# A change to a kernel

A Trainium2 kernel in raw Bass. Each change is traced through the code before it is run; then its result is given, and at the end why.

## The inputs

The reference program's inputs, by name, type and shape:

~~~text
x: float32 [1, 256, 256, 128]
L0_conv_mask: float32 [1, 256, 256]
L0_conv_ln_w: float32 [128]
L0_conv_ln_b: float32 [128]
L0_conv_w_tri: float32 [128, 4]
L0_conv_w_q: float32 [128, 128]
L0_conv_w_k: float32 [128, 128]
L0_conv_w_v: float32 [128, 128]
L0_conv_w_g: float32 [128, 128]
L0_conv_b_g: float32 [128]
L0_conv_w_o: float32 [128, 128]
L0_conv_b_o: float32 [128]
L1_conv_in_proj_w: float32 [512, 128]
L1_conv_conv_w: float32 [256, 1, 3, 3]
L1_conv_conv_b: float32 [256]
L1_conv_x_proj_w: float32 [4, 40, 256]
L1_conv_dt_projs_w: float32 [4, 256, 8]
L1_conv_dt_projs_b: float32 [4, 256]
L1_conv_A_logs: float32 [1024, 16]
L1_conv_Ds: float32 [1024]
L1_conv_ln_w: float32 [256]
L1_conv_ln_b: float32 [256]
L1_conv_out_proj_w: float32 [128, 256]
~~~

## The kernel

This version passes the check below. Parts that the changes do not touch are left out, as marked.

~~~python
import math
from contextlib import ExitStack
import concourse.bass as bass
from concourse import mybir
P = 128
ALU = mybir.AluOpType
ACT = mybir.ActivationFunctionType
F32 = mybir.dt.float32
BF16 = mybir.dt.bfloat16
def wait(eng, sem, value):
    if not (isinstance(value, int) and value <= 0):
        eng.wait_ge(sem, value)
def turns(n, h, more=0):
    return (n - h) * 8 + 16 * more
def layer0(nc, T, N):
    HD, NH = 32, 4
    NT = N // P
    x_rows = T["x"][0]
    xnT = nc.dram_tensor("l0_xnT", [N // 2, P, 2 * N], F32, kind="Internal").ap()
    trid = nc.dram_tensor("l0_tri", [NH, N, N], F32, kind="Internal").ap()
    maskd = nc.dram_tensor("l0_mask", [3, N, N], BF16, kind="Internal").ap()
    with ExitStack() as ctx:
        def sb(name, shape, dt=F32):
            return ctx.enter_context(nc.sbuf_tensor(name, shape, dt))
        ident0 = sb("ident0", [P, P])
# ... lines 26 to 33 left out
        held1 = sb("held1", [P, 10])
        mean_w = sb("mean_w", [P, P])
        with ExitStack() as c:
# ... lines 37 to 50 left out
            with nc.Block() as block:
                @block.sync
                def _(sp):
                    for k in range(CH):
                        wait(sp, s_red, k - 1)
                        sp.dma_start(xin[:, k % 2].rearrange("p t c -> p (t c)"), xv[:, k]).then_inc(s_x[k % 2], 16)
                        if k == 0:
                            sp.dma_start(ident0[:], T["ident"]).then_inc(s_w, 16)
# ... lines 59 to 62 left out
                def _(dve):
# ... lines 64 to 79 left out
                    nc.vector.tensor_tensor(dev[:], dev[:], dev[:], ALU.mult).then_inc(s_v, 1)
                    dve.wait_ge(s_v, 3)
                    nc.vector.tensor_tensor(dev[:], dev[:], mvg[:, :, 1], ALU.add).then_inc(s_v, 1)
# ... lines 83 to 93 left out
                def _(act):
                    act.wait_ge(s_p, 2)
                    nc.scalar.activation(std[:], ps[:, 1, 0:32], ACT.Sqrt, bias=eps0[:]).then_inc(s_s, 1)
        with ExitStack() as c:
            W2 = 2 * NT
            NP = N // 2
            BUFS = 4
            xt = c.enter_context(nc.sbuf_tensor("xt", [P, BUFS, W2, P], F32))
            xh = c.enter_context(nc.sbuf_tensor("xh", [P, BUFS, W2, P], F32))
# ... lines 103 to 106 left out
            tr = c.enter_context(nc.sbuf_tensor("tr", [NH, BUFS, W2 * P], F32))
            wtri = c.enter_context(nc.sbuf_tensor("wtri", [P, NH], F32))
            mk = c.enter_context(nc.sbuf_tensor("mk", [P, NT, N], F32))
            mk1 = c.enter_context(nc.sbuf_tensor("mk1", [P, NT, N], F32))
            mb = c.enter_context(nc.sbuf_tensor("mb", [P, 3, NT, N], BF16))
            pt = c.enter_context(nc.psum_tensor("pt", [P, 2, 512], F32))
            pb = c.enter_context(nc.psum_tensor("pb", [NH, 2, 512], F32))
# ... lines 114 to 128 left out
            def pairs(eng, turn):
                every = ("new", "mid", "end")
                turn(0, 0, ("new",))
                turn(1, 1, ("new", "mid"))
                for t in range(2, 2 * BUFS):
                    turn(t, t % BUFS, every)
                with eng.Fori(2, NP // BUFS - 1) as i:
                    for h in range(BUFS):
                        turn(BUFS * i + h, h, every)
                for t in range(NP - BUFS, NP):
                    turn(t, t % BUFS, every)
                turn(NP, 0, ("mid", "end"))
                turn(NP + 1, 1, ("end",))
            def dmas(n, h, more=0):
                return (n - h) * 16 // BUFS + 16 * more if isinstance(n, int) else (n - h) * (16 // BUFS) + 16 * more
            with nc.Block() as block:
                @block.sync
                def _(sp):
                    sp.dma_start(wtri[:], T["w_tri"], allow_slow_non_contiguous=True).then_inc(s_w, 16)
                    sp.dma_start(mk[:], T["mask"][0].rearrange("(a p) n -> p a n", p=P)).then_inc(s_w, 16)
                    def load(n, h):
                        wait(sp, s_gn, n * 2 - 7)
                        src = x_rows[bass.ds(2 * n, 2)] if not isinstance(n, int) else x_rows[2 * n:2 * n + 2]
                        sp.dma_start(xt[:, h], src.rearrange("r (a p) c -> p (r a) c", p=P)).then_inc(s_x[h], 16)
                    def store_xn(n, h):
                        sp.wait_ge(s_xo, n + 1)
                        sp.dma_start(xnT[n] if isinstance(n, int) else xnT[bass.ds(n, 1)].rearrange("o p t -> (o p) t"), xo[:, h]).then_inc(s_so[h], 16)
                    def store_bias(n, h):
                        sp.wait_ge(s_tr, n + 1)
                        dst = trid[:, bass.ds(2 * n, 2), :] if not isinstance(n, int) else trid[:, 2 * n:2 * n + 2, :]
                        sp.dma_start(dst, tr[:, h].rearrange("h (r n) -> h r n", r=2)).then_inc(s_st[h], 16)
                    def turn(t, h, stages):
                        if not (isinstance(t, int) and t + 2 >= NP):
                            load(t + 2, (h + 2) % BUFS)
                        if "mid" in stages:
                            store_xn(t - 1, (h - 1) % BUFS)
                        if "end" in stages:
                            store_bias(t - 2, (h - 2) % BUFS)
                    load(0, 0)
                    load(1, 1)
                    pairs(sp, turn)
# ... lines 170 to 177 left out
                def _(pool):
                    def turn(n, h, stages):
                        if "new" not in stages:
                            return
                        pool.wait_ge(s_x[h], dmas(n, h, 1))
                        wait(pool, s_t, n - 3)
                        nc.gpsimd.tensor_tensor(xh[:, h], xt[:, h], gmx[:].unsqueeze(1).to_broadcast([P, W2, P]), ALU.subtract).then_inc(s_gn, 1)
                        pool.wait_ge(s_gn, n * 2 + 1)
                        nc.gpsimd.tensor_tensor(xh[:, h], xh[:, h], grx[:].unsqueeze(1).to_broadcast([P, W2, P]), ALU.mult).then_inc(s_gn, 1)
                    pairs(pool, turn)
                @block.vector
                def _(dve):
                    dve.wait_ge(s_w, 32)
                    nc.vector.tensor_scalar(mk[:], mk[:], 1.0, -1e9, ALU.subtract, ALU.mult).then_inc(s_m, 1)
# ... lines 192 to 201 left out
                    def turn(t, h, stages):
                        m = (h - 1) % BUFS
                        if "new" in stages:
                            dve.wait_ge(s_gn, t * 2 + 2)
                            for a in range(W2):
                                last = nc.vector.bn_stats(bs[:, h, a], xh[:, h, a])
                            last.then_inc(s_bn, 1)
                        if "mid" in stages:
                            dve.wait_ge(s_sd, t)
                            nc.vector.reciprocal(sd[:, m], sd[:, m]).then_inc(s_rc, 1)
                        if "new" in stages:
                            dve.wait_ge(s_bn, t * 2 + 1)
                            nc.vector.memset(held0[:], 0.0)
                            for a in range(W2):
                                last = nc.vector.bn_aggr(mv0[:, h, a], bs[:, h, a])
                            last.then_inc(s_bn, 1)
                        if "mid" in stages:
                            dve.wait_ge(s_rc, t)
                            for a in range(W2):
                                last = nc.vector.tensor_scalar(xh[:, m, a], xh[:, m, a], mv0[:, m, a, 0:1], sd[:, m, a:a + 1],
                                                               ALU.subtract, ALU.mult)
                            last.then_inc(s_ln, 1)
                    pairs(dve, turn)
                @block.scalar
                def _(act):
                    def turn(t, h, stages):
                        if "new" in stages:
                            act.wait_ge(s_bn, t * 2 + 2)
                            nc.scalar.activation(sd[:, h], mv0[:, h, :, 1], ACT.Sqrt, bias=eps0[:]).then_inc(s_sd, 1)
                        if "end" in stages:
                            n, e = t - 2, (h - 2) % BUFS
                            act.wait_ge(s_b, n + 1)
                            wait(act, s_st[e], dmas(n, e))
                            nc.scalar.mul(tr[:, e], pb[:, h % 2], -1.0).then_inc(s_tr, 1)
                        if "mid" in stages:
                            n, m = t - 1, (h - 1) % BUFS
                            act.wait_ge(s_t, n + 1)
                            wait(act, s_so[m], dmas(n, m))
                            nc.scalar.activation(xo[:, m], pt[:, m % 2], ACT.Identity, bias=lb[:], scale=lw[:]).then_inc(s_xo, 1)
                    pairs(act, turn)
                @block.tensor
                def _(pe):
                    pe.wait_ge(s_w, 32)
                    def turn(t, h, stages):
                        if "end" in stages:
                            pe.wait_ge(s_xo, t - 1)
                            wait(pe, s_tr, t - 3)
                            pe.matmul(pb[:, h % 2], wtri[:], xo[:, (h - 2) % BUFS], start=True, stop=True).then_inc(s_b, 1)
                        if "mid" in stages:
                            m = (h - 1) % BUFS
                            pe.wait_ge(s_ln, t)
                            wait(pe, s_xo, t - 2)
                            for a in range(W2):
                                mm = pe.transpose(pt[:, m % 2, a * P:(a + 1) * P], xh[:, m, a], ident0[:])
                            mm.then_inc(s_t, 1)
                    pairs(pe, turn)
        with ExitStack() as c:
            def sc(name, shape, dt=F32):
                return c.enter_context(nc.sbuf_tensor(name, shape, dt))
            def sem(name):
                return c.enter_context(nc.semaphore(name))
            tri = sc("tri", [P, NT, NH, N])
            wqk = sc("wqk", [P, 2, P])
            wvg = sc("wvg", [P, 2, P])
            wo0 = sc("wo0", [P, P])
            bg = sc("bg", [P, P])
            bo = sc("bo", [P, 1])
            grp = sc("grp", [P, P])
            ones3 = sc("ones3", [P, P], BF16)
            xn = sc("xn", [P, 2, N])
            xr = sc("xr", [P, 2, NT, P])
            mrow = sc("mrow", [P, 2, N], BF16)
            qk = sc("qk", [P, 2, 2, N])
            vv = sc("vv", [P, 2, NT, P])
            ge = sc("ge", [P, 2, NT, P])
            ss = sc("ss", [P, 2, NH, NT, N])
            nmx = sc("nmx", [P, 2, NH, NT])
            pT = sc("pT", [P, NH, NT, N])
            den = sc("den", [P, NT, NH, HD])
            se = sc("se", [P, 2, NT, NH])
            rse = sc("rse", [P, NT, NH])
            fT = sc("fT", [P, N])
            goT = sc("goT", [P, 2, N])
            xo1 = sc("xo1", [P, 2, N])
            stats = sc("stats", [P, N, 6])
# ... lines 287 to 293 stand in the diff
            s_sc = sem("s_scC")
            s_tf = sem("s_tfC")
            s_tv = sem("s_tvC")
            s_ta = sem("s_taC")
            s_gt = sem("s_gtC")
            s_gs = sem("s_gsC")
            s_fc = sem("s_fcC")
            s_xf = sem("s_xfC")
            s_xe = sem("s_xeC")
            s_qe = sem("s_qeC")
            s_ve = sem("s_veC")
            s_ge = sem("s_geC")
            s_sm = sem("s_smC")
            s_ex = sem("s_exC")
            s_dn = sem("s_dnC")
# ... lines 309 to 321 stand in the diff
            with nc.Block() as block:
                @block.sync
                def _(sp):
                    for k, name in enumerate(("w_q", "w_k")):
                        sp.dma_start(wqk[:, k], T[name]).then_inc(s_w, 16)
                    for k, name in enumerate(("w_v", "w_g")):
                        sp.dma_start(wvg[:, k], T[name]).then_inc(s_w, 16)
                    sp.dma_start(wo0[:], T["w_o"]).then_inc(s_w, 16)
                    sp.dma_start(bg[:], T["b_g"].partition_broadcast(P)).then_inc(s_w, 16)
                    sp.dma_start(bo[:], T["b_o"].rearrange("(p o) -> p o", o=1)).then_inc(s_w, 16)
# ... lines 332 to 347 stand in the diff
                        if "new" in stages:
                            sp.dma_start(xr[:, h], x_rows[bass.ds(r, 1)].rearrange("o (a p) c -> p (o a) c", p=P)).then_inc(s_xr[h], 16)
                    all_rows(sp, turn)
                    for h in range(2):
                        sp.wait_ge(s_out[h], 8 * N)
                @block.tensor
# ... lines 354 to 393 stand in the diff
                                pe.matmul(banks[:, 2 + d, a * N:(a + 1) * N], qk[rows_d, h, 0, a * P:(a + 1) * P], qk[rows_d, h, 1, :],
                                          start=True, stop=False)
                            for d in range(NH):
                                mm = pe.matmul(banks[:, 2 + d, a * N:(a + 1) * N], ones3[HD * d:HD * d + 3], mrow[HD * d:HD * d + 3, h],
# ... lines 398 to 430 stand in the diff
                    pe.wait_ge(s_f, 4)
                    pe.matmul(ps_qk[:, 4:5], grp[:], dv[:], start=True, stop=True).then_inc(s_fp, 1)
# ... lines 433 to 466 stand in the diff
                @block.vector
                def _(dve):
                    nc.vector.memset(ones3[:], 1.0).then_inc(s_ini, 1)
                    dve.wait_ge(s_w, 16 * 8)
                    dve.wait_ge(s_tri, 16 * NT)
                    def factors(r, h):
                        dve.wait_ge(s_ex, r * NH + NH)
                        nc.vector.reciprocal(rse[:], se[:, h]).then_inc(s_dn, 1)
                        dve.wait_ge(s_ge, r + 1)
                        wait(dve, s_gt, r)
                        dve.wait_ge(s_dn, r * 2 + 1)
                        nc.vector.scalar_tensor_tensor(out=den[:].rearrange("p a h d -> p (a h) d"),
                                                       in0=ge[:, h].rearrange("p a (h d) -> p (a h) d", h=NH), scalar=1.0,
                                                       in1=rse[:].rearrange("p a h -> p (a h)").unsqueeze(2).to_broadcast([P, NT * NH, HD]),
                                                       op0=ALU.add, op1=ALU.mult).then_inc(s_dn, 1)
                    def gated(r, h):
# ... lines 483 to 510 stand in the diff
                            dve.wait_ge(s_xe, r - 1)
                            nc.vector.memset(held1[:, 8 + h:9 + h], 0.0)
                            at = stats[:, r - 2] if isinstance(r, int) else stats[:, bass.ds(r - 2, 1)].rearrange("p o s -> p (o s)")
                            nc.vector.bn_stats(at, xo1[:, h]).then_inc(s_bn, 1)
                    all_rows(dve, turn)
                    dve.wait_ge(s_bn, N)
                    nc.vector.bn_aggr(mvc[:], stats[:].rearrange("p r s -> p (r s)")).then_inc(s_f, 1)
                    dve.wait_ge(s_fp, 1)
                    dve.wait_ge(s_f, 1)
                    nc.vector.tensor_copy(gm[:], ps_qk[:, 0:1])
                    nc.vector.tensor_tensor(dv[:], mvc[:, 0:1], ps_qk[:, 0:1], ALU.subtract).then_inc(s_f, 1)
                    dve.wait_ge(s_f, 2)
                    nc.vector.tensor_tensor(dv[:], dv[:], dv[:], ALU.mult).then_inc(s_f, 1)
                    dve.wait_ge(s_f, 3)
                    nc.vector.tensor_tensor(dv[:], dv[:], mvc[:, 1:2], ALU.add).then_inc(s_f, 1)
                    dve.wait_ge(s_fa, 1)
                    nc.vector.reciprocal(gs[:], gs[:]).then_inc(s_f, 1)
                    dve.wait_ge(s_f, 5)
        with ExitStack() as c:
            RN = 8
            NC = N // RN
            xa = c.enter_context(nc.sbuf_tensor("xa", [P, 2, RN, N], F32))
            xb = c.enter_context(nc.sbuf_tensor("xb", [P, 2, RN, N + 2], F32))
            z = c.enter_context(nc.sbuf_tensor("z", [P, N + 2], F32))
            s_i = c.enter_context(nc.semaphore("s_iN"))
            s_x = [c.enter_context(nc.semaphore(f"s_xN{h}")) for h in range(2)]
            s_n = c.enter_context(nc.semaphore("s_nN"))
            s_o = [c.enter_context(nc.semaphore(f"s_oN{h}")) for h in range(2)]
            s_z = c.enter_context(nc.semaphore("s_zN"))
            def chunks(eng, step):
                step(0, 0)
                step(1, 1)
                with eng.Fori(1, NC // 2) as i:
                    step(2 * i, 0)
                    step(2 * i + 1, 1)
            with nc.Block() as block:
                @block.sync
                def _(sp):
# ... lines 549 to 551 left out
                    def step(k, h):
                        wait(sp, s_n, k - 1)
# ... lines 554 to 557 left out
                def _(act):
                    def step(k, h):
                        act.wait_ge(s_n, k + 1)
                        act.dma_start(T["xgp"][:, bass.ds(RN * k + 1, RN), :], xb[:, h]).then_inc(s_o[h], 16)
                    chunks(act, step)
                    for h in range(2):
                        act.wait_ge(s_o[h], 8 * NC)
                @block.vector
                def _(dve):
# ... lines 567 to 569 left out
                    def step(k, h):
                        dve.wait_ge(s_x[h], turns(k, h, 1))
                        wait(dve, s_o[h], turns(k, h))
                        nc.vector.tensor_scalar(xb[:, h, :, 1:N + 1], xa[:, h], gm[:], gs[:], ALU.subtract, ALU.mult).then_inc(s_n, 1)
                    chunks(dve, step)
def layer1(nc, T, H, W):
    NB_ROW = W // 32
    NB = (H // 16) * NB_ROW
    KS = (0, 2, 1, 3)
    TABLES = "natural_log_exp_and_others"
    NST = 16
    UN = 4 * NST
    HB = 4
    PLAIN_ODD = (7,)
    C_EVEN = (10,)
    def turned(v):
        return v % 2 == 1 and v % NST not in PLAIN_ODD
    def c_pool(v):
        return v % 2 == 1 or v % NST in C_EVEN
    def turned_of(v):
        return sum(turned(w) for w in range(v))
# ... lines 591 to 598 left out
    NT, NP, NCP, NCD = turned_of(UN), plain_of(UN), c_pool_of(UN), c_dve_of(UN)
    with ExitStack() as ctx:
# ... lines 601 to 605 left out
        dbx = ctx.enter_context(nc.psum_tensor("dbx", [P, 2, 512], F32))
        yps = ctx.enter_context(nc.psum_tensor("yps", [P, 4, 256], F32))
        cps = ctx.enter_context(nc.psum_tensor("cps", [P, 512], F32))
        misc = ctx.enter_context(nc.psum_tensor("misc", [P, 512], F32))
# ... lines 610 to 663 left out
        with ExitStack() as c2:
# ... lines 665 to 684 left out
            with nc.Block() as block:
                @block.sync
                def _(sp):
# ... lines 688 to 703 left out
                    for dst, src in loads:
                        sp.dma_start(dst, src, allow_slow_non_contiguous=True).then_inc(s_ld, 16)
# ... lines 706 to 712 left out
                def _(dve):
# ... lines 714 to 722 left out
                    for f in range(2):
                        for t in range(9):
                            last = nc.vector.tensor_scalar(tmpw[:, f * 9 + t], win[:, f], cw[:, f, t:t + 1], None, ALU.mult)
                    last.then_inc(s_scaled, 1)
                    nc.vector.tensor_copy(selc[:], selF)
                    nc.vector.tensor_scalar(dtc[:], dtb[:], -1.0, 20.0, ALU.mult, ALU.add)
                    nc.vector.tensor_tensor(dsum[:], dsr[:, 0], dsr[:, 1], ALU.add).then_inc(s_v, 1)
                    dve.wait_ge(s_v, 2)
                    nc.vector.tensor_tensor(dsum[:], dsum[:], dsr[:, 2], ALU.add).then_inc(s_v, 1)
                    dve.wait_ge(s_v, 3)
                    nc.vector.tensor_tensor(dsum[:], dsum[:], dsr[:, 3], ALU.add).then_inc(s_v, 1)
                    nc.vector.tensor_scalar(nident[:], ident[0:96, 0:96], -1.0, None, ALU.mult)
                    dve.wait_ge(s_v, 4)
                    for f in range(2):
                        nc.vector.tensor_scalar(dsd[:, f], ident[:], dsum[:, f:f + 1], None, ALU.mult)
                    dve.wait_ge(s_a, 1)
                    nc.vector.tensor_scalar(aneg[:], a4[:], -1.0, None, ALU.mult)
# ... lines 740 to 766 left out
                def _(act):
                    act.wait_ge(s_ld, 16 * 14)
                    nc.scalar.activation(a4[:], a4[:], ACT.Exp).then_inc(s_a, 1)
# ... lines 770 to 854 left out
        POST = order(("post",))
# ... lines 856 to 862 left out
        def phases(eng, emit):
# ... lines 864 to 866 left out
            if NB > 2:
                with eng.Fori(1, NB - 1) as b:
# ... lines 869 to 878 left out
        def row0(b):
            return b // NB_ROW * 8 if not isinstance(b, int) else (b // NB_ROW) * 8
        def col0(b):
            return b % NB_ROW * 32
        with nc.Block() as block:
            @block.sync
            def _(sp):
# ... lines 886 to 917 left out
                def store(b):
                    for s in range(2):
                        for w in range(4):
                            dst = outd[0, bass.ds(row0(b) + s * (H // 2), 8), bass.ds(col0(b) + 8 * w, 8), :]
                            sp.dma_start(dst, outt[64 * s:64 * s + 64, w, :]).then_inc(s_ot, 16)
# ... lines 923 to 970 left out
            def _(pe):
                def job(ph, j, b):
# ... lines 973 to 979 left out
                    if what == "conv":
# ... lines 981 to 983 left out
                        for t in range(TAPS[f][slot], TAPS[f][slot + 1]):
                            dy, dx = t // 3, t % 3
                            mm = pe.matmul(misc[:, :], wconv[:, f, t], xg[:, :, dy:dy + 8, dx:dx + 32],
                                           start=(t == 0), stop=(t == 8))
                        if t == 8:
                            mm.then_inc(s_mf, 1)
                    elif what == "to_pixels":
                        q = j[2]
                        pe.wait_ge(s_silu, b + 1)
                        for p in range(2):
                            for f in range(2):
                                mm = pe.transpose(misc[:, (2 * p + f) * P:(2 * p + f + 1) * P], xc[:, f, 2 * q + p], ident[:])
                        mm.then_inc(s_mf, 1)
                    elif what == "permute":
                        p = j[2]
                        for f in range(2):
                            mm = pe.matmul(misc[:, f * 256:f * 256 + 256], xcT[:, p, f * P:(f + 1) * P], pfwd[:], start=True, stop=True)
                        mm.then_inc(s_mf, 1)
                    elif what == "xproj":
                        step = j[2]
                        for f in range(2):
                            mm = pe.matmul(misc[0:104, :], wx[:, KS[step], f], xs[:, KS[step] % 2, f],
                                           start=(f == 0), stop=(f == 1))
                        mm.then_inc(s_mf, 1)
# ... lines 1008 to 1012 left out
                    elif what == "split":
                        pe.matmul(misc[0:96, :], nident[:], part[:, j[2] % 2], start=False, stop=True,
                                  skip_group_check=True).then_inc(s_mf, 1)
                    elif what == "unpermute":
                        q = j[2]
                        pe.wait_ge(s_yout, b * 4 + 4)
                        for p in range(2):
                            for o in range(2):
                                mm = pe.matmul(misc[:, p * 256:p * 256 + 256], pbwd[:, o], yT[:, 2 * q + p, o * 256:o * 256 + 256],
                                               start=(o == 0), stop=(o == 1))
                        mm.then_inc(s_mf, 1)
                    elif what == "turn_back":
# ... lines 1025 to 1027 left out
                        for f in range(2):
                            for p in range(2):
                                mm = pe.transpose(misc[:, (2 * f + p) * P:(2 * f + p + 1) * P], yp[:, 2 * q + p, f * P:(f + 1) * P], ident[:])
                        mm.then_inc(s_mf, 1)
                    elif what == "out":
                        pe.wait_ge(s_g, b + 1)
                        pe.wait_ge(s_x1w, b + 1)
                        for p in range(4):
                            dst = misc[:, p * P:(p + 1) * P]
                            for f in range(2):
                                pe.matmul(dst, g[:, f, p * P:(p + 1) * P], wo[:, f], start=(f == 0), stop=False)
                            mm = pe.matmul(dst, x1w[:, p * P:(p + 1) * P], ident[:], start=False, stop=True)
                        mm.then_inc(s_mf, 1)
# ... lines 1041 to 1045 left out
                def side(step, k, b):
                    n = b * 4 + step
                    if k == 0:
                        for p in range(4):
                            mm = pe.transpose(cps[:, p * P:(p + 1) * P], xdbl[:, step % 2, p * P:(p + 1) * P], ident[:])
                    else:
                        if k == 1:
                            pe.wait_ge(s_dtu, n + 1)
                        for p in range(2):
                            for f in range(2):
                                at = (2 * (k - 1) + p) * P
                                mm = pe.transpose(cps[:, (2 * p + f) * P:(2 * p + f + 1) * P], dtu[:, step % 2, f, at:at + P], ident[:])
                    mm.then_inc(s_cf, 1)
                def fill(v, b):
                    pe.wait_ge(s_dba, b * NT + (turned_of(v) + 1))
                    wait(pe, s_scan, b * UN + (v - 1))
                    for p in range(4):
                        for f in range(2):
                            mm = pe.transpose(dbx[:, f, p * P:(p + 1) * P], dbT[:, turned_of(v) % 2, p, f * P:(f + 1) * P], ident[:])
                    mm.then_inc(s_fill, 1)
                def total(u, b):
# ... lines 1067 to 1071 left out
                    for p in range(4):
                        if first and p % 2 == 0 and (u or not (isinstance(b, int) and b == 0)):
                            pe.wait_ge(s_yout, b * 4 + (2 if u else 0) - 1 + p // 2)
                        for f in range(2):
                            mm = pe.matmul(yps[:, p, f * P:(f + 1) * P], hc[:, u % HB, f * 512 + p * P:f * 512 + (p + 1) * P],
                                           ident[:], is_transpose=True, start=first and p % 2 == 0 and f == 0,
                                           stop=(u % 32 == 31), skip_group_check=True)
                    mm.then_inc(s_y, 1)
# ... lines 1080 to 1130 left out
            def _(act):
                def take(ph, j, b):
# ... lines 1133 to 1136 left out
                    if what == "conv":
                        nc.scalar.activation(xc[:, j[2]].rearrange("p w (r x) -> p r w x", x=8),
                                             misc[:].rearrange("p (r w x) -> p r w x", w=4, x=8),
                                             ACT.Identity, bias=convb[:, j[2]:j[2] + 1]).then_inc(s_me, 1)
# ... lines 1141 to 1143 left out
                    elif what == "to_pixels":
                        nc.scalar.copy(xcT[:, 2 * j[2]:2 * j[2] + 2], misc[:].rearrange("p (a c) -> p a c", a=2)).then_inc(s_me, 1)
                    elif what == "out":
                        act.wait_ge(s_ot, b * 128 + 16)
                        nc.scalar.copy(outt[:], misc[:].rearrange("p (w c) -> p w c", w=4)).then_inc(s_me, 1)
                    elif what == "permute":
                        p = j[2]
                        wait(act, s_dtu, b * 4)
                        nc.scalar.copy(xs[:, :, :, p * P:(p + 1) * P].rearrange("p o f l -> p f o l"),
                                       misc[:].rearrange("p (f o l) -> p f o l", f=2, o=2)).then_inc(s_me, 1)
                    elif what == "xproj":
                        n = b * 4 + j[2]
                        wait(act, s_bst, n * 16 - 16)
                        nc.scalar.copy(xdbl[0:104, j[2] % 2], misc[0:104, :])
                        wait(act, s_cb, n * (NCD // 4) - NCD // 4)
                        nc.scalar.copy(part[:, j[2] % 2], misc[0:96, :]).then_inc(s_me, 1)
                    elif what == "split":
                        r = 64 if j[3] == 1 else 32
                        nc.scalar.copy(part[0:r, j[2] % 2], misc[0:r, :]).then_inc(s_me, 1)
                    elif what == "dt":
                        step, f = j[2], j[3]
                        nc.scalar.activation(vab[:, f], misc[:], ACT.Relu, bias=dtc[:, KS[step], f:f + 1], scale=-1.0).then_inc(s_soft, 1)
                    elif what == "unpermute":
                        nc.scalar.copy(yp[:, 2 * j[2]:2 * j[2] + 2], misc[:].rearrange("p (a c) -> p a c", a=2)).then_inc(s_me, 1)
                    elif what == "turn_back":
                        q = j[2]
                        nc.scalar.activation(g[:, 0, 256 * q:256 * q + 256], misc[:, 0:256], ACT.Identity,
                                             bias=lnb[:, 0:1], scale=lnw[:, 0:1])
                        nc.scalar.activation(g[:, 1, 256 * q:256 * q + 256], misc[:, 256:512], ACT.Identity,
                                             bias=lnb[:, 1:2], scale=lnw[:, 1:2]).then_inc(s_me, 1)
                def logarithm(step, f, b):
                    n = b * 4 + step
                    act.wait_ge(s_soft, n * 6 + (3 * f + 1))
                    nc.scalar.activation(vab[:, f], vab[:, f], ACT.Exp, scale=-1.0).then_inc(s_soft, 1)
                    act.wait_ge(s_soft, n * 6 + (3 * f + 2))
                    nc.scalar.activation(vab[:, f], vab[:, f], ACT.Ln, scale=math.exp(20.0), bias=1.0).then_inc(s_soft, 1)
                def silus(ph, conv, gate, b):
                    nc.scalar.preload_act_table(ACT.Silu)
                    act.wait_ge(s_me, ph.misc(("pre", "conv", 1, len(TAPS[1]) - 2) if conv else ("own", "gate", 1)))
                    if gate:
                        wait(act, s_g, b)
# ... lines 1185 to 1189 left out
                def rstd_of(b):
                    act.wait_ge(s_stat, b * 2 + 2)
                    nc.scalar.activation(rstd[:], mv[:, :, 1], ACT.Ln, bias=epsc[:]).then_inc(s_rs, 1)
                    act.wait_ge(s_rs, b * 2 + 1)
                    nc.scalar.activation(rstd[:], rstd[:], ACT.Exp, scale=-0.5).then_inc(s_rs, 1)
# ... lines 1195 to 1225 left out
                def scale(v, b, blocks):
# ... lines 1227 to 1303 left out
                end = Phase(("post",), POST, NB, n)
# ... lines 1305 to 1312 left out
            def _(dve):
# ... lines 1314 to 1373 left out
                end = Phase(("post",), POST, NB, n)
# ... lines 1375 to 1444 left out
def shape_constants():
# ... lines 1446 to 1459 left out
    turned = (order % 8) * 8 + order // 8
# ... lines 1461 to 1480 left out
def kernel(**inputs):
# ... lines 1482 to 1491 left out
    N = inputs["x"].shape[1]
# ... lines 1493 to 1495 left out
~~~

## The check

Each version is built for the chip and then run in the instruction-level simulator with its race detector on. The run must end, and the outputs must be finite and agree with the reference within bounds. A version can fail by a data race, a semaphore race, a deadlock, NaN or inf, wrong values, a read of memory that it has not written, or a refusal by the build. The simulator fills memory that was never written with NaN and refuses most reads of bytes that still belong to an earlier tile. The race detector takes semaphore waits and drains, with what follows from them, as order. Queue order serves between TensorE's matmuls and transposes, except in the row-tile case below; on another engine it does not order a compute instruction's write after an earlier compute instruction's read, whatever the distance. It also counts as data races, when nothing orders them, two engines on one PSUM bank and 32-partition quadrant, reads included; two matmuls from different row tiles of one tiling mode into one bank and quadrant; and two Pool instructions in which different Q7 cores both read or both write the same 16 partitions, the cores being counted from each operand's start partition. A wait on an engine's compute instruction covers its earlier compute instructions. Most reads of SBUF or PSUM bytes last written under another tensor's name are refused, padding included.

## Change 1, to the kernel above

~~~diff
--- before.py
+++ after.py
@@ -287,7 +287,9 @@
             mvc = sc("mvc", [P, 2])
             dv = sc("dv", [P, 1])
             banks = c.enter_context(nc.psum_tensor("banks", [P, 8, 512], F32))
-            ps_qk, ps_vg, ps_o, ps_x = (banks[:, b] for b in (0, 1, 6, 7))
+            ps_qk, ps_vg = banks[:, 0], banks[:, 1]
+            ps_out, ps_o = banks[:, 0, 0:N], banks[:, 0, N:2 * N]
+            ps_f = banks[:, 6, 0:N]
             s_w, s_tri, s_ini = sem("s_wC"), sem("s_triC"), sem("s_iniC")
             s_xn, s_xr, s_mk, s_out = ([sem(f"{n}C{h}") for h in range(2)] for n in ("s_xn", "s_xr", "s_mk", "s_out"))
             s_qk, s_vg, s_o = sem("s_qkC"), sem("s_vgC"), sem("s_oC")
@@ -309,13 +311,16 @@
             s_bn = sem("s_bnC")
             s_f, s_fp, s_fa = sem("s_fC"), sem("s_fpC"), sem("s_faC")
             def all_rows(eng, turn):
-                turn(0, 0, ("new",))
-                turn(1, 1, ("new", "mid"))
+                every = ("next", "new", "mid", "end")
+                turn(0, 0, ("next", "new"))
+                turn(1, 1, ("next", "new", "mid"))
                 for r in (2, 3, 4):
-                    turn(r, r % 2, ("new", "mid", "end"))
-                with eng.Fori(2, N // 2 - 1) as i:
-                    turn(2 * i + 1, 1, ("new", "mid", "end"))
-                    turn(2 * i + 2, 0, ("new", "mid", "end"))
+                    turn(r, r % 2, every)
+                with eng.Fori(2, N // 2 - 2) as i:
+                    turn(2 * i + 1, 1, every)
+                    turn(2 * i + 2, 0, every)
+                turn(N - 3, 1, every)
+                turn(N - 2, 0, every)
                 turn(N - 1, 1, ("new", "mid", "end"))
                 turn(N, 0, ("mid", "end"))
                 turn(N + 1, 1, ("end",))
@@ -332,16 +337,21 @@
                     sp.dma_start(grp[:], T["group"]).then_inc(s_w, 16)
                     for a in range(NT):
                         sp.dma_start(tri[:, a], trid[:, a * P:(a + 1) * P, :].rearrange("h p n -> p h n")).then_inc(s_tri, 16)
-                    def load_row(r, h):
+                    def load_xn(r, h):
                         sp.dma_start(xn[:, h], xnT[bass.ds((r - h) // 2, 1), :, h * N:h * N + N].rearrange("o p t -> (o p) t")).then_inc(s_xn[h], 16)
+                    def load_mask(r, h):
                         for d in range(NH):
                             sp.dma_start(mrow[HD * d:HD * d + 3, h], maskd[:, bass.ds(r, 1), :].rearrange("q o n -> q (o n)")).then_inc(s_mk[h], 16)
+                    load_xn(0, 0)
+                    load_mask(0, 0)
+                    load_xn(1, 1)
                     def turn(r, h, stages):
-                        if isinstance(r, int) and r == 0:
-                            load_row(0, 0)
-                        if "new" in stages and not (isinstance(r, int) and r == N - 1):
+                        if "next" in stages:
+                            if not (isinstance(r, int) and r + 2 >= N):
+                                sp.wait_ge(s_vg, r + 1)
+                                load_xn(r + 2, h)
                             wait(sp, s_sc, r * NH)
-                            load_row(r + 1, 1 - h)
+                            load_mask(r + 1, 1 - h)
                         if "end" in stages:
                             sp.wait_ge(s_xe, r - 1)
                             sp.dma_start(T["x1T"][:, bass.ds(r - 2, 1), :].rearrange("c o n -> c (o n)"), xo1[:, h]).then_inc(s_out[h], 16)
@@ -354,40 +364,23 @@
                 def _(pe):
                     pe.wait_ge(s_w, 16 * 8)
                     pe.wait_ge(s_ini, 1)
-                    def project(r, h):
+                    def project_qk(r, h):
                         pe.wait_ge(s_xn[h], turns(r, h, 1))
-                        wait(pe, s_qe, r)
+                        wait(pe, s_gs, r - 2)
+                        wait(pe, s_xe, r - 3)
                         for k in range(2):
                             mm = pe.matmul(ps_qk[:, k * N:(k + 1) * N], wqk[:, k], xn[:, h], start=True, stop=True)
                         mm.then_inc(s_qk, 1)
+                    def project_vg(r, h):
                         wait(pe, s_ve, r * 2)
                         for a in range(NT):
                             mm = pe.matmul(ps_vg[:, a * 256:(a + 1) * 256], xn[:, h, a * P:(a + 1) * P],
                                            wvg[:].rearrange("p k c -> p (k c)"), start=True, stop=True)
                         mm.then_inc(s_vg, 1)
-                    def turned(r, h):
-                        for d in range(NH):
-                            pe.wait_ge(s_ex, r * NH + (d + 1))
-                            for k in range(NT):
-                                for a in range(NT):
-                                    mm = pe.transpose(banks[:, 2 + d, (k * NT + a) * P:(k * NT + a + 1) * P],
-                                                      ss[:, h, d, a, k * P:(k + 1) * P], ident0[:])
-                            mm.then_inc(s_tf, 1)
-                    def sums(r, h):
-                        wait(pe, s_gs, r)
-                        pe.wait_ge(s_ve, r * 2 + 1)
-                        pe.wait_ge(s_tv, r * 3 + 3)
-                        pe.wait_ge(s_ta, r + 1)
-                        for k in range(NT):
-                            for d in range(NH):
-                                mm = pe.matmul(ps_o[HD * d:HD * d + HD, 0:N], vv[:, h, k, HD * d:HD * d + HD], pT[:, d, k],
-                                               start=(k == 0), stop=(k == NT - 1))
-                        mm.then_inc(s_o, 1)
                     def scores(r, h):
                         pe.wait_ge(s_mk[h], NH * turns(r, h, 1))
                         pe.wait_ge(s_qe, r + 1)
-                        wait(pe, s_tv, r * 3)
-                        wait(pe, s_ta, r)
+                        wait(pe, s_sm, r * NH)
                         for a in range(NT):
                             for d in range(NH):
                                 rows_d = slice(HD * d, HD * d + HD)
@@ -398,33 +391,65 @@
                                                start=False, stop=True)
                                 if a == NT - 1:
                                     mm.then_inc(s_sc, 1)
+                    def turned(r, h, d):
+                        pe.wait_ge(s_ex, r * NH + (d + 1))
+                        if d == 0:
+                            wait(pe, s_fc, r)
+                        elif d == 2:
+                            pe.wait_ge(s_tv, r * 2 + 1)
+                        else:
+                            wait(pe, s_ta, r * 2 + d // 2)
+                        for k in range(NT):
+                            for a in range(NT):
+                                mm = pe.transpose(banks[:, 6 + d % 2, (k * NT + a) * P:(k * NT + a + 1) * P],
+                                                  ss[:, h, d, a, k * P:(k + 1) * P], ident0[:])
+                        mm.then_inc(s_tf, 1)
+                    def sums(r, h):
+                        wait(pe, s_gs, r)
+                        pe.wait_ge(s_ve, r * 2 + 1)
+                        pe.wait_ge(s_tv, r * 2 + 2)
+                        pe.wait_ge(s_ta, r * 2 + 2)
+                        for k in range(NT):
+                            for d in range(NH):
+                                mm = pe.matmul(ps_o[HD * d:HD * d + HD], vv[:, h, k, HD * d:HD * d + HD], pT[:, d, k],
+                                               start=(k == 0), stop=(k == NT - 1))
+                        mm.then_inc(s_o, 1)
                     def turn_factors(r):
                         pe.wait_ge(s_dn, r * 2 + 2)
-                        wait(pe, s_xe, r)
                         for a in range(NT):
-                            mm = pe.transpose(ps_x[:, a * P:(a + 1) * P], den[:, a].rearrange("p h d -> p (h d)"), ident0[:])
+                            mm = pe.transpose(ps_f[:, a * P:(a + 1) * P], den[:, a].rearrange("p h d -> p (h d)"), ident0[:])
                         mm.then_inc(s_gt, 1)
                     def output(r, h):
                         pe.wait_ge(s_gs, r + 1)
                         pe.wait_ge(s_xr[h], turns(r, h, 1))
                         wait(pe, s_xe, r)
                         for a in range(NT):
-                            dst = ps_x[:, N + a * P:N + (a + 1) * P]
-                            pe.matmul(dst, wo0[:], goT[:, h, a * P:(a + 1) * P], start=True, stop=False)
-                            mm = pe.matmul(dst, xr[:, h, a], ident0[:], start=False, stop=True)
+                            dst = ps_out[:, a * P:(a + 1) * P]
+                            pe.matmul(dst, wo0[:], goT[:, h, a * P:(a + 1) * P], start=True, stop=False, skip_group_check=True)
+                            mm = pe.matmul(dst, xr[:, h, a], ident0[:], is_transpose=True, start=False, stop=True, skip_group_check=True)
                         mm.then_inc(s_xf, 1)
                     def turn(r, h, stages):
                         if "new" in stages:
-                            project(r, h)
+                            scores(r, h)
+                        if "mid" in stages:
+                            turned(r - 1, 1 - h, 0)
+                            turned(r - 1, 1 - h, 1)
+                        if "next" in stages:
+                            project_qk(r + 1, 1 - h)
+                        if "mid" in stages:
+                            turned(r - 1, 1 - h, 2)
+                            turned(r - 1, 1 - h, 3)
+                        if "next" in stages:
+                            pe.wait_ge(s_qe, r + 2)
                         if "end" in stages:
                             output(r - 2, h)
                         if "mid" in stages:
-                            turned(r - 1, 1 - h)
-                        if "new" in stages:
-                            scores(r, h)
-                        if "mid" in stages:
                             sums(r - 1, 1 - h)
                             turn_factors(r - 1)
+                        if "next" in stages:
+                            project_vg(r + 1, 1 - h)
+                    project_qk(0, 0)
+                    project_vg(0, 0)
                     all_rows(pe, turn)
                     pe.wait_ge(s_f, 1)
                     pe.matmul(ps_qk[:, 0:2], grp[:], mvc[:], start=True, stop=True).then_inc(s_fp, 1)
@@ -433,34 +458,47 @@
                 @block.scalar
                 def _(act):
                     def turn(r, h, stages):
+                        def weights(d):
+                            act.wait_ge(s_sm, r * NH + (d + 1))
+                            for a in range(NT):
+                                last = nc.scalar.activation(ss[:, h, d, a], ss[:, h, d, a], ACT.Exp, scale=-1.0, bias=nmx[:, h, d, a:a + 1],
+                                                            accum_out=se[:, h, a, d:d + 1])
+                            last.then_inc(s_ex, 1)
+                        def turn_out(d):
+                            act.wait_ge(s_tf, r * NH + (d + 1 - NH))
+                            wait(act, s_o, r - 1)
+                            nc.scalar.copy(pT[:, d].rearrange("p k n -> p (k n)"), banks[:, 7]).then_inc(s_ta, 1)
                         if "new" in stages:
-                            act.wait_ge(s_qk, r + 1)
-                            wait(act, s_sc, r * NH - NH)
-                            nc.scalar.mul(qk[:, h, 0], ps_qk[:, 0:N], float(-1.0 / HD ** 0.5))
-                            nc.scalar.copy(qk[:, h, 1], ps_qk[:, N:2 * N]).then_inc(s_qe, 1)
+                            act.wait_ge(s_ve, r * 2 + 2)
+                            nc.scalar.activation(ge[:, h], ge[:, h], ACT.Tanh, scale=0.5).then_inc(s_ge, 1)
                         if "mid" in stages:
-                            act.wait_ge(s_tf, r * NH + (2 - NH))
-                            wait(act, s_o, r - 1)
-                            nc.scalar.copy(pT[:, 1].rearrange("p k n -> p (k n)"), banks[:, 3]).then_inc(s_ta, 1)
+                            turn_out(1)
+                        if "new" in stages:
+                            weights(0)
+                        if "next" in stages:
+                            copy_qk(r + 1, 1 - h)
+                        if "mid" in stages:
+                            turn_out(3)
+                        if "new" in stages:
+                            weights(1)
                         if "end" in stages:
                             act.wait_ge(s_xf, r - 1)
                             wait(act, s_out[h], turns(r - 2, h))
                             wait(act, s_bn, r - 3)
-                            nc.scalar.activation(xo1[:, h], ps_x[:, N:2 * N], ACT.Identity, bias=bo[:]).then_inc(s_xe, 1)
+                            nc.scalar.activation(xo1[:, h], ps_out, ACT.Identity, bias=bo[:]).then_inc(s_xe, 1)
                         if "new" in stages:
-                            act.wait_ge(s_ve, r * 2 + 2)
-                            nc.scalar.activation(ge[:, h], ge[:, h], ACT.Tanh, scale=0.5).then_inc(s_ge, 1)
-                        for d in range(NH):
-                            if "mid" in stages and d == 1:
-                                act.wait_ge(s_gt, r)
-                                wait(act, s_gs, r - 1)
-                                nc.scalar.mul(fT[:], ps_x[:, 0:N], 0.5).then_inc(s_fc, 1)
-                            if "new" in stages:
-                                act.wait_ge(s_sm, r * NH + (d + 1))
-                                for a in range(NT):
-                                    last = nc.scalar.activation(ss[:, h, d, a], ss[:, h, d, a], ACT.Exp, scale=-1.0, bias=nmx[:, h, d, a:a + 1],
-                                                                accum_out=se[:, h, a, d:d + 1])
-                                last.then_inc(s_ex, 1)
+                            weights(2)
+                        if "mid" in stages:
+                            act.wait_ge(s_gt, r)
+                            wait(act, s_gs, r - 1)
+                            nc.scalar.mul(fT[:], ps_f, 0.5).then_inc(s_fc, 1)
+                        if "new" in stages:
+                            weights(3)
+                    def copy_qk(r, h):
+                        act.wait_ge(s_qk, r + 1)
+                        nc.scalar.mul(qk[:, h, 0], ps_qk[:, 0:N], float(-1.0 / HD ** 0.5))
+                        nc.scalar.copy(qk[:, h, 1], ps_qk[:, N:2 * N]).then_inc(s_qe, 1)
+                    copy_qk(0, 0)
                     all_rows(act, turn)
                     act.wait_ge(s_fp, 2)
                     nc.scalar.activation(gs[:], ps_qk[:, 4:5], ACT.Sqrt, bias=eps0[:]).then_inc(s_fa, 1)
@@ -483,28 +521,35 @@
                         dve.wait_ge(s_o, r + 1)
                         dve.wait_ge(s_fc, r + 1)
                         wait(dve, s_xf, r - 1)
-                        nc.vector.tensor_tensor(goT[:, h], ps_o[:, 0:N], fT[:], ALU.mult).then_inc(s_gs, 1)
+                        nc.vector.tensor_tensor(goT[:, h], ps_o, fT[:], ALU.mult).then_inc(s_gs, 1)
                     def turn(r, h, stages):
-                        if "mid" in stages:
-                            for d in (0, 2, 3):
-                                dve.wait_ge(s_tf, r * NH + (d + 1 - NH))
-                                wait(dve, s_o, r - 1)
-                                nc.vector.tensor_copy(pT[:, d].rearrange("p k n -> p (k n)"), banks[:, 2 + d]).then_inc(s_tv, 1)
+                        def top(d):
+                            dve.wait_ge(s_sc, r * NH + (d + 1))
+                            nc.vector.memset(held1[:, NH * h + d:NH * h + d + 1], 0.0)
+                            for a in range(NT):
+                                last = nc.vector.tensor_tensor_reduce(ss[:, h, d, a], banks[:, 2 + d, a * N:(a + 1) * N], tri[:, a, d],
+                                                                      1.0, 3.0e38, ALU.add, ALU.min, nmx[:, h, d, a:a + 1])
+                            last.then_inc(s_sm, 1)
+                        def turn_out(d):
+                            dve.wait_ge(s_tf, r * NH + (d + 1 - NH))
+                            wait(dve, s_o, r - 1)
+                            nc.vector.tensor_copy(pT[:, d].rearrange("p k n -> p (k n)"), banks[:, 6]).then_inc(s_tv, 1)
                         if "new" in stages:
                             dve.wait_ge(s_vg, r + 1)
                             vg = ps_vg.rearrange("p (a k c) -> p a k c", a=NT, k=2)
                             nc.vector.tensor_copy(vv[:, h], vg[:, :, 0]).then_inc(s_ve, 1)
                             nc.vector.tensor_tensor(ge[:, h], vg[:, :, 1], bg[:].unsqueeze(1).to_broadcast([P, NT, P]), ALU.add).then_inc(s_ve, 1)
+                            top(0)
                         if "mid" in stages:
+                            turn_out(0)
                             factors(r - 1, 1 - h)
                         if "new" in stages:
-                            for d in range(NH):
-                                dve.wait_ge(s_sc, r * NH + (d + 1))
-                                nc.vector.memset(held1[:, NH * h + d:NH * h + d + 1], 0.0)
-                                for a in range(NT):
-                                    last = nc.vector.tensor_tensor_reduce(ss[:, h, d, a], banks[:, 2 + d, a * N:(a + 1) * N], tri[:, a, d],
-                                                                          1.0, 3.0e38, ALU.add, ALU.min, nmx[:, h, d, a:a + 1])
-                                last.then_inc(s_sm, 1)
+                            top(1)
+                        if "mid" in stages:
+                            turn_out(2)
+                        if "new" in stages:
+                            top(2)
+                            top(3)
                         if "mid" in stages:
                             gated(r - 1, 1 - h)
                         if "end" in stages:
~~~

### Trace

1. Hunks in order, with N = 256, NT = 2:
- PSUM views: ps_qk is bank 0 and ps_vg is bank 1. ps_out is bank 0 columns 0:256, ps_o is bank 0 columns 256:512, and ps_f is bank 6 columns 0:256.
- all_rows: a "next" stage is added, with Fori(2, N//2-2) and two peeled turns.
- sync: load_xn runs two rows ahead behind s_vg; load_mask runs one ahead behind s_sc.
- tensor: project is split in two. turned now goes one head at a time into banks 6 and 7. Waits are new in project_qk, scores, turned, sums and turn_factors. output uses `is_transpose=True`. The turn is reordered.
- scalar: copy_qk moves one row ahead; turn_out(1) and turn_out(3) read bank 7; xo1 is made after weights(1), fT after weights(2).
- vector: turn_out(0) and turn_out(2) read bank 6, interleaved with top(0..3); gated reads ps_o in bank 0.

2. Turn coverage. Explicit turns are 0 to 4. The loop's i = 2..125 gives rows 5..252, then 253, 254, 255, 256 and 257 follow. Each row is met once with slot r % 2. "next" at r = 254 projects row 255, and turn 255 has no "next". Counts agree.

3. sync loads. Row r+2 goes into xn[:, h] after `sp.wait_ge(s_vg, r + 1)`, which is project_vg(r), the last reader of xn row r. At r = 254 the guard skips row 256. load_mask(r+1) waits s_sc ≥ 4r, so scores(r-1) is done with that slot. The prologue loads rows 0 and 1 and mask 0. Closed.

4. Can the new order deadlock? Take turn 2.
- PE scores(2) needs s_qe 3 (copy_qk(2), in ACT turn 1) and s_sm 8 (top(3) of row 1).
- turned(1,0) needs s_ex 5 and s_fc 1, both in ACT turn 1.
- turned(1,1) needs s_ta 2, from turn 1.
- project_qk(3) needs s_gs 1 and a value of 0 on s_xe.
- turned(1,2) needs s_tv 3, DVE's turn_out(0) in turn 2, which follows top(0), and that needs only scores(2).
- turned(1,3) needs s_ta 3, ACT's turn_out(1).
- `pe.wait_ge(s_qe, r + 2)` = 4 needs copy_qk(3), after weights(0), which needs top(0).
- output(0) needs s_gs 1; sums(1) needs s_tv 4 and s_ta 4. ACT's turn_out(3) follows copy_qk(3), and DVE's turn_out(2) follows top(1).
- turn_factors(1) needs s_dn 4 from factors(1), whose s_ex 8 is from ACT turn 1.

No cycle appears. In turn 0, ACT's Tanh needs s_ve 2, and project_vg(0) is issued before the turns.

5. Banks 6 and 7. turned(r,0) writes bank 6 after s_fc ≥ r, so fT of row r-1 has been read. turned(r,2) waits s_tv ≥ 2r+1, so turn_out(0) is done. turn_factors(r) follows sums(r), which waits s_tv ≥ 2r+2. On bank 7, d = 1 waits s_ta ≥ 2r and d = 3 waits 2r+1. Every read is closed before the next write.

6. Banks 1 to 5. scores(r) waits s_sm ≥ 4r, which covers all four top reads of row r-1. project_vg(r+1) waits s_ve ≥ 2(r+1), both reads of row r. Closed.

7. pT and the SBUF slots. turn_out of row r-1 waits s_o ≥ r-1, so sums(r-2) has read pT. DVE rewrites vv[h] for row r after s_vg ≥ r+1. project_vg(r) follows sums(r-2) on PE, and MATMULs complete in program order, so vv[h] and ss[h] of row r-2 are free. qk[1-h] is rewritten after s_qk ≥ r+2, behind scores(r-1) on PE.

8. Is output legal? Its fp32 operands keep the stationary xr and moving ident0, with `is_transpose=True, start=False`. total() already has this form on fp32 data and sums with it. The start on a = 1 clears bits in bank 0 only after the a = 0 pair is complete, so no partial sum is lost. sums' four heads use separate 32-partition quadrants.

9. Bank 0 now has three PE writers (project_qk, output, sums) and readers on ACT (copy_qk, xo1) and DVE (gated). Before project_qk(r+1), the waits are s_gs ≥ r-1 (gated of row r-2) and s_xe ≥ r-2 (xo1 of row r-3). These were the last bank 0 reads, so this is closed. Before output(r-2), the wait s_qe ≥ r+2 closes copy_qk(r+1).

10. Is sums(r-1) ordered with the ACT read of ps_out for row r-2? In turn 2 PE issues output(0), which increments s_xf to 1, then sums(1). The waits of sums(1) are `wait(pe, s_gs, r)` = 1, s_ve ≥ 3, s_tv ≥ 4 and s_ta ≥ 4. ACT's turn 2 runs Tanh, turn_out(1), weights(0), copy_qk(3), turn_out(3) (s_ta = 4), weights(1), and only then `act.wait_ge(s_xf, r - 1)` and the activation reading ps_out. s_ta 4 therefore comes before that read and cannot cover it.

11. Another path? s_gs 1 is gated(0), in DVE turn 1. s_tv 4 is turn_out(2) in DVE turn 2, whereas DVE's `dve.wait_ge(s_xe, r - 1)` stands after gated in that turn. s_ve 3 is from turn 1. No wait of sums(1) implies s_xe ≥ 1. The removed turn_factors wait `wait(pe, s_xe, r)` came after sums and protected bank 7; before this change ps_o had bank 6 to itself.

12. So ACT reads bank 0 columns 0:256 on all partitions while PE may write bank 0 columns 256:512 on all four quadrants. The columns are disjoint, but the Trainium skill's PSUM page says a collision goes by bank and quadrant, whatever the address. After output(0), sums(1) can go at once, and ACT's read becomes ready on the same s_xf. This repeats every turn from 2 to 256.

13. gated(r-1) against xo1(r-2), both reads of bank 0: gated waits s_fc ≥ r, and fT follows xo1 on ACT, so the semaphore covers the earlier read. This one is ordered.

14. Tail: PE's s_f ≥ 1 follows s_bn ≥ N, hence all of xo1 and gated, before ps_qk is reused. Closed.

15. Weighing: no deadlock, illegal operand or wrong value emerged. The unordered pair sums(r-1) / xo1(r-2) on bank 0 is missing an order on every schedule and first arises in turn 2. A data race is the forecast.

Verdict before the run: it fails with a data race (chance of passing: 5 in 100).

### Result

The version failed with a data race.

~~~text
PsumBankConflict: PSUM bank conflict (core 0): Activation READ(banks) and the earlier PE WRITE(banks) both use PSUM bank 0, partitions 0-31, and nothing orders them: the earlier instruction is PE instruction #755 and engine Activation is only synchronized with PE instructions through #750.
Prior Instruction I-1604 :  PE Matmult out=[dt.float32@banks_set+256:[[4096, 32], [1, 256]]] in=[dt.float32@pT_set+256:[[2048, 128], [1, 256]], dt.float32@vv_set+384:[[512, 128], [1, 32]]] start_tensor_calc=False stop_tensor_calc=True tile_size=(128, 32) tile_position=(0, 0) 
Current Instruction I-2318 : ACT Activation wait:S[s_xfC]>=1 out=[dt.float32@xo1_set:[[512, 128], [1, 256]]] in=[dt.float32@banks_set:[[4096, 128], [1, 256]], dt.float32@bo_set:[[1, 128], [1, 1]], 1, 0] func=ActivationFunctionType.Identity  update:S[s_xeC]++1
~~~

## Trying a fix

Steps 10 to 12 found this fault. PE instruction #755 is a sums(1) matmul into bank 0 from column 256, partitions 0-31. The Activation waiting for s_xfC ≥ 1 is the xo1 read for row 0, synchronized with PE only through #750. sums(r) must wait for s_xe ≥ r.

~~~diff
--- before.py
+++ after.py
@@ -407,4 +407,5 @@
                     def sums(r, h):
                         wait(pe, s_gs, r)
+                        wait(pe, s_xe, r)
                         pe.wait_ge(s_ve, r * 2 + 1)
                         pe.wait_ge(s_tv, r * 2 + 2)
~~~

In turn r, sums(r-1) now waits for s_xe ≥ r-1, the increment of the xo1 activation for row r-2. Its s_xf comes from output(r-2), already issued, and weights(1) needs top(1), which stands before gated and needs nothing of sums(r-1), so no cycle forms. Project_qk and output already wait for the other bank 0 readers. The remaining risk is a hidden fault in later rows or in left-out lines. Chance of passing: 90 in 100.

The patched version passed the check.

The pass confirms that the added `wait(pe, s_xe, r)` orders `sums` behind the `xo1` read and causes no deadlock; the patched version was not run on a chip. It cures the fault. The price is that in turn r `sums(r-1)`, and the PE work queued behind it, start only after the `xo1` read of row r-2. In the forecast, "Project_qk and output already wait" is incomplete: the wait for `copy_qk` is `pe.wait_ge(s_qe, r + 2)` in `turn`.

## Why change 1 failed

The deciding rule is in the check and in the Trainium skill's PSUM page: bank and quadrant count, not columns. Before the change, `ps_o` was in bank 6 and the output in bank 7, so the pair never met. The page measured a TensorE write against a ScalarE read raising `PSUM_COLLISION`, with wrong data in colliding reads.

On a chip. A run whose accesses overlap would be harmed; this kernel's chip run is not run.

The trace in hindsight. The forecast was right. Step 10 decided it, by setting the waits of `sums(1)` against ACT's order in turn 2; step 11 ruled out indirect paths and step 12 supplied the bank rule. Step 1 is wrong to list `turn_factors` among the functions with new waits: the diff only removes its `wait(pe, s_xe, r)`, as step 11 says. In `sums` no wait is new either; only the counts for `s_tv` and `s_ta` change. The first run stopped at this conflict, in turn 2, and so could not fully test the passes in steps 4 to 9, 13 and 14. The patched version adds one wait, keeps the rest of the change and passed, so the check found no second fault behind the first.

To carry over. When a change packs two PSUM regions into one bank, check that semaphores order every two accesses by different engines that share a 32-partition quadrant of it, in one direction or the other, reads included and even where the columns are disjoint.
